# A change to a kernel

A Trainium2 kernel in raw Bass. Each change is traced through the code before it is run; then its result is given, and at the end why.

## The inputs

The reference program's inputs, by name, type and shape:

~~~text
x: float32 [6250, 256]
src: int32 [100000]
dst: int32 [100000]
edge_attr_3: float32 [100000, 3]
L0_gnn_W: float32 [256, 256]
L0_gnn_a_src: float32 [8, 32]
L0_gnn_a_dst: float32 [8, 32]
L0_gnn_edge_W: float32 [256, 3]
L0_gnn_edge_b: float32 [256]
L0_gnn_bias: float32 [256]
L0_mix_w_norm1: float32 [256]
L0_mix_w_qkv: float32 [256, 768]
L0_mix_w_out: float32 [256, 256]
L0_mix_b_out: float32 [256]
L0_mix_w_norm2: float32 [256]
L0_ffn_Wg: float32 [8, 256]
L0_ffn_bg: float32 [8]
L0_ffn_W1: float32 [8, 1024, 256]
L0_ffn_b1: float32 [8, 1024]
L0_ffn_W2: float32 [8, 256, 1024]
L0_ffn_b2: float32 [8, 256]
~~~

## The kernel

This version passes the check below. Parts that the changes do not touch are left out, as marked.

~~~python
from contextlib import ExitStack
import numpy as np
import concourse.bass as bass
from concourse import mybir
ALU = mybir.AluOpType
ACT = mybir.ActivationFunctionType
AX = mybir.AxisListType
F32 = mybir.dt.float32
BF16 = mybir.dt.bfloat16
I32 = mybir.dt.int32
P = 128
D = 256
KC = D // P
HEADS = 8
HD = D // HEADS
N = 6250
NT = 50
# ... lines 18 to 29 left out
SG = 4
# ... lines 31 to 34 left out
ATT_EPS = 1e-6
class Steps:
    def __init__(self, base=0):
        self.base, self.n = base, 0
# ... lines 39 to 57 stand in the diff
        block = ctx.enter_context(nc.Block())
        @block.gpsimd
        def _(pool):
            step = Steps()
            nc.gpsimd.memset(c.ident[:], 0.0).then_inc(pool_step, 1)
            pool.wait_ge(pool_step, step.last())
            nc.gpsimd.affine_select(out=c.ident[:], in_=c.ident[:], compare_op=ALU.not_equal, fill=1.0,
                                    base=0, pattern=[[-1, P]], channel_multiplier=1).then_inc(pool_step, 1)
            pool.wait_ge(pool_step, step.last())
            nc.gpsimd.tensor_copy(c.ident16[:], c.ident[:])
            nc.gpsimd.memset(c.ones[:], 1.0)
            nc.gpsimd.memset(c.minus_half[:], -0.5)
            nc.gpsimd.iota(c.lane16[:], [[1, P]], base=0, channel_multiplier=0,
                           allow_small_or_imprecise_dtypes=True)
def fold_weights(nc, c, W, WT, a_src, a_dst, w_norm1, w_qkv, wall):
    with ExitStack() as ctx:
        sb = lambda name, shape, dt=F32: ctx.enter_context(nc.sbuf_tensor(name, shape, dt))
        sem = semaphores(nc, ctx)
# ... lines 76 to 80 left out
        block = ctx.enter_context(nc.Block())
        @block.sync
        def _(sp):
            sp.dma_start(w_rows[:], W.rearrange("(c p) k -> p c k", p=P)).then_inc(weights_in, 16)
            sp.dma_start(wall[:, :, 0:D], WT.rearrange("(c p) n -> p c n", p=P)).then_inc(weights_in, 16)
            qkv = w_qkv.rearrange("(c p) n -> p c n", p=P)
            sp.dma_start(wall[:, :, COL_QK:COL_QK + 2 * D], qkv[:, :, 0:2 * D]).then_inc(weights_in, 16)
            sp.dma_start(wall[:, :, COL_V:COL_V + D], qkv[:, :, 2 * D:3 * D]).then_inc(weights_in, 16)
            sp.dma_start(norm1[:], w_norm1.rearrange("(c p) -> p c", p=P),
                         allow_slow_non_contiguous=True).then_inc(weights_in, 16)
            sp.wait_ge(att_zero, 1)
            for h in range(HEADS):
                rows = slice(HD * h % P, HD * h % P + HD)
                for j, a in enumerate((a_dst, a_src)):
                    sp.dma_start(att[rows, HD * h // P, j * HEADS + h:j * HEADS + h + 1],
                                 a[h, :].rearrange("(d o) -> d o", o=1),
                                 allow_slow_non_contiguous=True).then_inc(att_in, 16)
        @block.vector
        def _(dve):
            nc.vector.memset(att[:], 0.0).then_inc(att_zero, 1)
            dve.wait_ge(weights_in, 5 * 16)
            for k in range(KC):
                nc.vector.tensor_scalar(wall[:, k, COL_V:COL_S], wall[:, k, COL_V:COL_S], norm1[:, k:k + 1], None,
                                        ALU.mult).then_inc(scaled, 1)
            dve.wait_ge(folded, 1)
            nc.vector.tensor_copy(wall[:, :, COL_S:WALL], c.ps[0][:, 0:KC * 2 * HEADS].rearrange("p (k n) -> p k n", k=KC))
        @block.tensor
        def _(pe):
            pe.wait_ge(weights_in, 5 * 16)
            pe.wait_ge(att_in, 16 * 2 * HEADS)
            for k in range(KC):
                for m in range(KC):
                    last = nc.tensor.matmul(c.ps[0][:, k * 2 * HEADS:(k + 1) * 2 * HEADS],
                                            w_rows[:, m, k * P:(k + 1) * P], att[:, m, :],
                                            start=(m == 0), stop=(m == KC - 1))
            last.then_inc(folded, 1)
def wait_apart(eng, sem, value, passed):
    eng.wait_ge(sem, value)
    if not isinstance(value, int):
        eng.sem_inc(passed, 1)
def again(t, k):
    return not isinstance(t, int) or t >= k
def pipeline(eng, n, stages, unroll=2):
    far = max(lag for lag, _ in stages)
    def turn(T, r, j):
# ... lines 126 to 138 left out
def row_norms(nc, c, x, x_all, mean, rstd, r1):
    with ExitStack() as ctx:
        sb = lambda name, shape, dt=F32: ctx.enter_context(nc.sbuf_tensor(name, shape, dt))
        sem = semaphores(nc, ctx)
        CH = 5
# ... lines 144 to 146 left out
        x_in = [sem(f"x_in{n}") for n in range(CH)]
        step_sem, var_ready, rstd_ready, ms_ready = sem("norm_step"), sem("var_ready"), sem("rstd_ready"), sem("ms_ready")
        block = ctx.enter_context(nc.Block())
        @block.sync
        def _(sp):
            for n in range(CH):
                sp.dma_start(x_all[:, n * CT:(n + 1) * CT, :],
                             x[n * CT * P:(n + 1) * CT * P, :].rearrange("(t p) d -> p t d", p=P)).then_inc(x_in[n], 16)
        @block.vector
        def _(dve):
# ... lines 157 to 160 left out
            for n in range(CH):
                dve.wait_ge(x_in[n], 16)
# ... lines 163 to 181 left out
        def _(pool):
            power = c.minus_half[:].broadcast_to([P, NT])
            pool.wait_ge(var_ready, 2)
            nc.gpsimd.tensor_tensor(rstd[:], half[:], power, ALU.pow).then_inc(rstd_ready, 1)
            pool.wait_ge(ms_ready, 1)
            nc.gpsimd.tensor_tensor(r1[:], ms[:], power, ALU.pow)
def project_nodes(nc, c, x_all, mean, rstd, r1, wall, hparts, htab, stab, qtab, xntab):
    with ExitStack() as ctx:
        sb = lambda name, shape, dt=F32: ctx.enter_context(nc.sbuf_tensor(name, shape, dt))
        sem = semaphores(nc, ctx)
        R = 4
        xn, xT = sb("xn", [P, R, D]), sb("xT", [P, R, D])
# ... lines 194 to 198 left out
        xT_made, xT_ready, proj_made = sem("xT_made"), sem("xT_ready"), sem("proj_made")
# ... lines 200 to 206 left out
        block = ctx.enter_context(nc.Block())
        xT_ps = [c.ps[b][:, 0:D] for b in (0, 1)]
# ... lines 209 to 213 left out
        at = lambda buf, t: buf[:, bass.ds(t, 1)]
        @block.sync
        def _(sp):
            def store_xn(t, s, i):
                sp.wait_ge(xn_ready, t + 1)
                sp.dma_start(xntab[bass.ds(t * P, P), :], xn[:, s, :]).then_inc(xn_out[s], 16)
            def store(t, s, i):
# ... lines 221 to 233 left out
        def _(dve):
            def normalise(t, s, i):
                if again(t, R):
                    dve.wait_ge(xT_made, t - R + 1)
                    dve.wait_ge(xn_out[s], 16 * i)
                nc.vector.tensor_scalar(xn[:, s, :], at(x_all, t).rearrange("p o n -> p (o n)"),
                                        at(mean, t), at(rstd, t), ALU.subtract, ALU.mult).then_inc(xn_ready, 1)
# ... lines 241 to 285 left out
        def _(act):
            def copy_xT(t, s, i):
# ... lines 288 to 328 left out
def mix_nodes(nc, c, x, bias, w_out, b_out, w_norm2, qtab, xntab, ytab):
    with ExitStack() as ctx:
        sb = lambda name, shape, dt=F32: ctx.enter_context(nc.sbuf_tensor(name, shape, dt))
        sem = semaphores(nc, ctx)
        wo = sb("wo", [P, KC, D])
        rows_in = sb("rows_in", [P, 3, D])
        kv, mix, ksum = sb("kv", [P, KC, P]), sb("mix", [P, KC, D]), sb("ksum", [P, D])
        q, xn, xt = sb("q2", [P, 2, D]), sb("xn2", [P, 2, D]), sb("xt2", [P, 2, D])
        prod, qz = sb("prod", [P, 2, D]), sb("qz", [P, 2, D])
# ... lines 338 to 345 left out
        y_out = [sem(f"y_out{s}") for s in range(2)]
        prod_ready, dve_step = sem("prod_ready"), sem("dve_step3")
# ... lines 348 to 350 left out
        hb_ready, y_ready = sem("hb_ready"), sem("y_ready")
        block = ctx.enter_context(nc.Block())
# ... lines 353 to 359 left out
        def _(sp):
# ... lines 361 to 364 left out
            def load(t, s, i):
# ... lines 366 to 368 left out
                for buf, table in ((q, qtab), (xn, xntab), (xt, x)):
                    sp.dma_start(buf[:, s, :], table[bass.ds(t * P, P), :]).then_inc(tile_in[s], 16)
            def store(t, s, i):
                sp.wait_ge(y_ready, t + 1)
                sp.dma_start(ytab[bass.ds(t * P, P), :], y[:, s, :]).then_inc(y_out[s], 16)
            pipeline(sp, NT, [(0, load), (3, store)])
            for s in range(2):
                sp.wait_ge(y_out[s], 16 * (NT // 2))
        @block.gpsimd
        def _(pool):
            pool.wait_ge(setup_in, 4 * 16)
            pool.wait_ge(mix_ready, 1)
            def sums(t, s, i):
# ... lines 382 to 384 left out
                nc.gpsimd.tensor_tensor(prod[:, s, :], q[:, s, :], ksum[:], ALU.mult).then_inc(prod_ready, 1)
                nc.gpsimd.tensor_tensor(xn[:, s, :], xn[:, s, :], rows_in[:, 1, :], ALU.add)
                nc.gpsimd.tensor_tensor(xt[:, s, :], xt[:, s, :], rows_in[:, 0, :], ALU.add).then_inc(biased, 1)
            def norm(t, s, i):
                pool.wait_ge(h_ready, t + 1)
                if again(t, 2):
                    pool.wait_ge(y_ready, t - 1)
                    pool.wait_ge(y_out[s], 16 * i)
# ... lines 393 to 402 left out
        def _(dve):
# ... lines 404 to 412 left out
            def weigh(t, s, i):
                dve.wait_ge(prod_ready, t + 1)
                nc.vector.tensor_reduce(den[:, s, :], heads(prod[:, s, :]), AX.X, ALU.add).then_inc(dve_step, 1)
# ... lines 416 to 422 left out
                nc.vector.tensor_tensor(heads(qz[:, s, :]), heads(q[:, s, :]),
                                        z[:, s, :].unsqueeze(2).broadcast_to([P, HEADS, HD]),
                                        ALU.mult).then_inc(qz_ready, 1)
            def add_residual(t, s, i):
                dve.wait_ge(att_made, t + 1)
                if again(t, 2):
                    dve.wait_ge(y_ready, t - 1)
# ... lines 430 to 432 left out
            def finish(t, s, i):
# ... lines 434 to 438 left out
                nc.vector.tensor_tensor(y[:, s, :], y[:, s, :], h[:, s, :], ALU.add).then_inc(y_ready, 1)
# ... lines 440 to 466 left out
        def _(act):
            def copy_qT(t, s, i):
                act.wait_ge(qT_made, t + 1)
                if again(t, 2):
                    act.wait_ge(att_made, t - 1)
                nc.scalar.copy(qT[:, s, :], qT_ps[s]).then_inc(qT_ready, 1)
            def squares(t, s, i):
                act.wait_ge(h_ready, t + 1)
                if again(t, 2):
                    act.wait_ge(r2_ready, t - 1)
                nc.scalar.activation(junk[:, s, :], h[:, s, :], ACT.Square,
                                     accum_out=ss[:, s:s + 1]).then_inc(ss_ready, 1)
            pipeline(act, NT, [(0, copy_qT), (1, squares)])
def plan_steps(nc, c, dst_t, src_t, attr_t, edge_w, wparts, dl, src, keys, blocks, block_row,
               attr_parts):
    with ExitStack() as ctx:
        sb = lambda name, shape, dt=F32: ctx.enter_context(nc.sbuf_tensor(name, shape, dt))
        sem = semaphores(nc, ctx)
# ... lines 485 to 488 left out
        count = sb("count", [P, NT])
# ... lines 490 to 499 left out
        block_i, tiles_i = sb("block_i", [P, SG], I32), sb("tiles_i", [P, SG, 2], I32)
        first_node = sb("first_node", [P, SG])
        dst_i, src_i = sb("dst_i", [P, 2 * SG, P], I32), sb("src_i", [P, 2 * SG, P], I32)
        dst_f, src_f = sb("dst_f", [P, 2 * SG, P]), sb("src_f", [P, 2 * SG, P])
        own = sb("own", [P, 2 * SG, P])
        attr = sb("attr", [P, 2 * SG, 4 * P])
        rest = sb("attr_rest", [P, 4 * P])
        split = sb("split", [P, SG, 3, 4, 2 * P], BF16)
# ... lines 508 to 515 stand in the diff
        @block.sync
        def _(sp):
            sp.dma_start(all_i[:], dst_t.rearrange("(p r) e -> p (r e)", p=COUNT_P)).then_inc(loaded, 16)
            sp.dma_start(ew[:], edge_w).then_inc(loaded, 16)
# ... lines 520 to 524 left out
            sp.wait_ge(blocks_ready, 1)
# ... lines 526 to 528 left out
            sp.dma_start(block_row[:], blocks).then_inc(stored, 16)
            for g in range(SG):
                sp.wait_ge(split_ready, g + 1)
# ... lines 532 to 537 left out
        def _(pool):
            nc.gpsimd.iota(pid[:], [[P, SG]], base=0, channel_multiplier=1,
                           allow_small_or_imprecise_dtypes=True).then_inc(iota_ready, 1)
            pool.wait_ge(tiles_ready, 1)
            for g in range(SG):
                for e in range(2):
                    at = bass.IndirectOffsetOnAxis(ap=tiles_i[:, g, e:e + 1], axis=0)
                    j = 2 * g + e
                    nc.gpsimd.indirect_dma_start(dst_i[:, j, :], None, dst_t, at).then_inc(tables_in, 16)
                    nc.gpsimd.indirect_dma_start(src_i[:, j, :], None, src_t, at).then_inc(tables_in, 16)
                    nc.gpsimd.indirect_dma_start(attr[:, j, :], None, attr_t, at).then_inc(attr_in, 16)
        @block.vector
        def _(dve):
# ... lines 551 to 592 left out
            dve.wait_ge(iota_ready, 1)
# ... lines 594 to 607 left out
            V.tensor_copy(block_i[:], block_f[:]).then_inc(blocks_ready, 1)
            done(V.tensor_copy(tiles_i[:, :, 0], tile_f[:]))
            done(V.tensor_scalar(tile_f[:], tile_f[:], 1.0, None, ALU.add))
            V.tensor_copy(tiles_i[:, :, 1], tile_f[:]).then_inc(tiles_ready, 1)
            done(V.tensor_scalar(first_node[:], block_f[:], float(P), None, ALU.mult))
            dve.wait_ge(tables_in, 4 * SG * 16)
            done(V.tensor_copy(dst_f[:], dst_i[:]))
            V.tensor_copy(src_f[:], src_i[:]).then_inc(fields_ready, 1)
            for g in range(SG):
# ... lines 617 to 622 left out
                V.scalar_tensor_tensor(out=own_g, in0=dst_g, scalar=first_node[:, g:g + 1], in1=own_g,
                                       op0=ALU.add, op1=ALU.mult).then_inc(fields_ready, 1)
# ... lines 625 to 631 left out
            dve.wait_ge(attr_in, 2 * SG * 16)
            for g in range(SG):
# ... lines 634 to 642 left out
                dve.sem_inc(split_ready, 1)
        @block.tensor
        def _(pe):
            pe.wait_ge(counted, NT)
            nc.tensor.matmul(c.ps[0][:, 0:NT], c.ones[0:COUNT_P, :], part[:], start=True, stop=True
                             ).then_inc(summed, 1)
            pe.wait_ge(fields_ready, 1 + SG)
            for g in range(SG):
                if g >= 2:
                    pe.wait_ge(taken, g - 1)
                for j, field in enumerate((dst_f, src_f, own)):
                    for e in range(2):
                        last = nc.tensor.transpose(c.ps[1 + 3 * (g % 2) + j][:, e * P:(e + 1) * P],
                                                   field[:, 2 * g + e, :], c.ident[:])
                last.then_inc(turned, 1)
QUAD = 4
# ... lines 659 to 678 stand in the diff
            sem("enc_made"), sem("enc_ready"), sem("hdst_made"), sem("eprod_ready"))
        red_ready, sum_step, alpha_ready = sem("red_ready"), sem("sum_step"), sem("alpha_ready")
        block = ctx.enter_context(nc.Block())
        turn_ps = [c.ps[b][:, :].bitcast(BF16).rearrange("p (k e) -> p k e", k=TILES) for b in (0, 1)]
        enc_ps, hdst_ps = [c.ps[2], c.ps[3]], [c.ps[4], c.ps[5]]
        sdst_ps = [c.ps[b][:, 0:TILES * HEADS] for b in (6, 7)]
        @block.sync
        def _(sp):
            def load(q, s, i):
                if again(q, 2):
                    sp.wait_ge(enc_made, QUAD * (q - 1))
                for j in range(3):
                    sp.dma_start(att[12 * j:12 * j + 12, s, :],
                                 attr_parts[:, bass.ds(q * QUAD, QUAD), :].rearrange("c p e -> c (p e)")
                                 ).then_inc(att_in[s], 16)
            pipeline(sp, NQ, [(0, load)])
# ... lines 695 to 703 stand in the diff
                for k in range(TILES):
# ... lines 705 to 711 stand in the diff
                pe.wait_ge(onehot_ready, q + 1)
                if again(q, 2):
                    pe.wait_ge(onehotT_ready, q - 1)
                for k in range(TILES):
# ... lines 716 to 722 stand in the diff
                    pe.wait_ge(alpha_ready, q - 1)
                for k in range(QUAD):
                    u, b = q * QUAD + k, k % 2
                    if again(u, 2):
                        pe.wait_ge(enc_ready, u - 1)
# ... lines 728 to 732 left out
                    if again(u, 2):
                        pe.wait_ge(prod_ready, u - 1)
                    rows = lambda j, lo, hi: hparts[:, bass.ds(blk[k], 1), j, lo:hi].rearrange("p o n -> p (o n)")
                    for e in range(2):
                        t = 2 * k + e
                        for j in range(3):
                            nc.tensor.matmul(hdst_ps[b][:, e * D:(e + 1) * D], onehotT[:, s, t, :], rows(j, 0, D),
                                             start=(j == 0), stop=(j == 2))
                        for j in range(3):
# ... lines 742 to 748 stand in the diff
                act.wait_ge(turned, q + 1)
                if again(q, 2):
                    act.wait_ge(hdst_made, QUAD * (q - 1))
                nc.scalar.copy(onehotT[:, s, :, :], turn_ps[s]).then_inc(onehotT_ready, 1)
            def relu(q, s, i):
                for k in range(QUAD):
                    u, b = q * QUAD + k, k % 2
                    act.wait_ge(enc_made, u + 1)
# ... lines 757 to 763 stand in the diff
            def onehots(q, s, i):
                if again(q, 2):
# ... lines 766 to 797 stand in the diff
FAR = 1e30
assert RC * RANGES == 2 * NS
def softmax_numerators(nc, c, keys, alpha, a, key, cross):
    with ExitStack() as ctx:
        sb = lambda name, shape, dt=F32: ctx.enter_context(nc.sbuf_tensor(name, shape, dt))
        sem = semaphores(nc, ctx)
# ... lines 804 to 813 left out
        block = ctx.enter_context(nc.Block())
# ... lines 815 to 873 left out
        def _(dve):
# ... lines 875 to 923 left out
            V.tensor_tensor(a, a, top[:], ALU.mult).then_inc(exp_ready, 1)
def sum_messages(nc, c, htab, dl, src, block_row, alpha, acc):
    with ExitStack() as ctx:
        sb = lambda name, shape, dt=F32: ctx.enter_context(nc.sbuf_tensor(name, shape, dt))
# ... lines 928 to 934 stand in the diff
        block = ctx.enter_context(nc.Block())
        SB = 4
        sum_ps = [c.ps[b][:, 0:HX] for b in range(SB)]
        @block.gpsimd
        def _(pool):
            def gather(q, s, i):
                if again(q, 2):
                    pool.wait_ge(rows_in[s], 16 * TILES * i)
                    pool.wait_ge(sums_made, QUAD * (q - 1))
                nc.gpsimd.tensor_copy(stage[:, s, :], src[:, bass.ds(q * QUAD, QUAD), :].rearrange(
                    "p n e -> p (n e)")).then_inc(staged, 1)
                wait_apart(pool, staged, q + 1, c.passed)
                for k in range(TILES):
                    nc.gpsimd.indirect_dma_start(
                        msg[:, s, k, :], None, htab,
                        bass.IndirectOffsetOnAxis(ap=stage[:, s, k:k + 1], axis=0)).then_inc(rows_in[s], 16)
            pipeline(pool, NQ, [(0, gather)])
        @block.vector
        def _(dve):
            V = nc.vector
            V.memset(acc, 0.0).then_inc(acc_ready, 1)
            def weigh(q, s, i):
                if again(q, 2):
                    dve.wait_ge(sums_made, QUAD * (q - 1))
                for k in range(TILES):
                    last = V.tensor_scalar(
                        onehot[:, s, k, :], c.lane16[:],
                        dl[:, bass.ds(q * QUAD + k // 2, 1), k % 2:k % 2 + 1].rearrange("p a b -> p (a b)"),
                        None, ALU.is_equal)
                last.then_inc(onehot_ready, 1)
                dve.wait_ge(rows_in[s], 16 * TILES * (i + 1))
                for k in range(QUAD):
                    m = msg[:, s, 2 * k:2 * k + 2, :].rearrange("p e (h d) -> p (e h) d", h=HEADS)
                    w = alpha[:, bass.ds((q * QUAD + k) * 2 * HEADS, 2 * HEADS)]
# ... lines 969 to 975 stand in the diff
                    dve.wait_ge(sums_made, u + 1)
                    dve.wait_ge(acc_ready, u + 1)
                    V.tensor_tensor(rows, sum_ps[k % SB], rows, ALU.add).then_inc(acc_ready, 1)
            pipeline(dve, NQ, [(0, weigh), (1, accumulate)])
# ... lines 980 to 998 left out
EXPERTS = 8
HIDDEN = 1024
HIC = HIDDEN // P
TOPK = 2
MT = (TOPK * N + EXPERTS * (P - 1)) // P
BW = HIDDEN + D
def finish_nodes(nc, c, acc, ytab, x1tab, gate_w, gate_b, biases, normed, scores, bias_parts):
    with ExitStack() as ctx:
        sb = lambda name, shape, dt=F32: ctx.enter_context(nc.sbuf_tensor(name, shape, dt))
        sem = semaphores(nc, ctx)
        gw, gb = sb("gw", [P, KC, EXPERTS]), sb("gb", [P, EXPERTS])
        bias, bias_rest = sb("bias", [EXPERTS, BW]), sb("bias_rest", [EXPERTS, BW])
# ... lines 1011 to 1016 left out
        y_in = [sem(f"y7_in{s}") for s in range(2)]
# ... lines 1018 to 1021 left out
        block = ctx.enter_context(nc.Block())
# ... lines 1023 to 1025 left out
        at = lambda buf, t: buf[:, bass.ds(t, 1), :].rearrange("p o n -> p (o n)")
        @block.sync
        def _(sp):
            sp.dma_start(gw[:], gate_w.rearrange("(c p) n -> p c n", p=P)).then_inc(consts_in, 16)
            sp.dma_start(gb[:], gate_b.rearrange("(o d) -> o d", o=1).broadcast_to([P, EXPERTS])).then_inc(consts_in, 16)
            sp.dma_start(bias[:], biases).then_inc(consts_in, 16)
            def load(t, s, i):
                if again(t, 2):
                    sp.wait_ge(x1_ready, t - 1)
                sp.dma_start(y[:, s, :], ytab[bass.ds(t * P, P), :]).then_inc(y_in[s], 16)
            def store(t, s, i):
                sp.wait_ge(x1_ready, t + 1)
                sp.dma_start(x1tab[bass.ds(t * P, P), :], x1[:, s, :]).then_inc(x1_out[s], 16)
# ... lines 1039 to 1065 left out
        def _(dve):
            V = nc.vector
            def add_graph(t, s, i):
# ... lines 1069 to 1073 left out
                V.tensor_tensor(heads(part[:, s, :]), heads(acc[:, bass.ds(t, 1), 0:D].rearrange("p o n -> p (o n)")),
                                rec[:, s, :].unsqueeze(2).broadcast_to([P, HEADS, HD]), ALU.mult).then_inc(dve_step, 1)
                dve.wait_ge(dve_step, 4 * t + 3)
                dve.wait_ge(y_in[s], 16 * (i + 1))
# ... lines 1078 to 1084 left out
            def norm(t, s, i):
# ... lines 1086 to 1089 left out
                V.tensor_scalar(fixed[:, s, :], x1[:, s, :], mv[:, s, 0:1], rstd[:, s:s + 1],
                                ALU.subtract, ALU.mult).then_inc(normed_ready, 1)
# ... lines 1092 to 1099 left out
        def _(pe):
            pe.wait_ge(consts_in, 48)
            def turn(t, s, i):
# ... lines 1103 to 1119 left out
        def _(act):
            def copy_nT(t, s, i):
                act.wait_ge(turned, t + 1)
                if again(t, 2):
                    act.wait_ge(gate_made, t - 1)
                nc.scalar.copy(nT[:, s, :], nT_ps[s]).then_inc(nT_ready, 1)
            pipeline(act, NN, [(0, copy_nT)])
def route(nc, c, scores, normed, xs, probs, slots, expert_row):
    with ExitStack() as ctx:
        sb = lambda name, shape, dt=F32: ctx.enter_context(nc.sbuf_tensor(name, shape, dt))
        sem = semaphores(nc, ctx)
        zeros = sb("zeros", [P, D])
        top, at = sb("top8", [P, NN, 8]), sb("at8", [P, NN, 8], mybir.dt.uint32)
# ... lines 1133 to 1138 left out
        both16, before = sb("both16", [P, NN * EXPERTS], BF16), sb("before", [P, P], BF16)
        ones16 = sb("ones16", [P, P], BF16)
        place, total, running = (sb(n, [P, NN, EXPERTS]) for n in ("place", "total", "running"))
        nrows, ntiles, tend, tstart = (sb(n, [P, EXPERTS]) for n in ("nrows", "ntiles", "tend", "tstart"))
        ntiles_i = sb("ntiles_i", [P, EXPERTS], I32)
        zero = sb("zero8", [P, NN])
        tile_id, passed = sb("tile_id", [P, MT]), sb("passed", [P, MT, EXPERTS])
        expert_f = sb("expert_f", [P, MT])
        slot_f = sb("slot_f", [P, TOPK, NN])
# ... lines 1148 to 1155 stand in the diff
            sp.wait_ge(iota_ready, 1)
            sp.dma_start(xs.rearrange("(p r) d -> p r d", p=P),
                         zeros[:].unsqueeze(1).broadcast_to([P, MT, D])).then_inc(zeroed, 16)
        @block.gpsimd
        def _(pool):
            nc.gpsimd.memset(zeros[:], 0.0).then_inc(iota_ready, 1)
# ... lines 1162 to 1165 left out
            nc.gpsimd.memset(ones16[:], 1.0).then_inc(iota_ready, 1)
            pool.wait_ge(iota_ready, 2)
            nc.gpsimd.affine_select(out=before[:], in_=ones16[:], compare_op=ALU.is_gt, fill=0.0, base=0,
                                    pattern=[[1, P]], channel_multiplier=-1).then_inc(iota_ready, 1)
            pool.wait_ge(slots_ready, 1)
            pool.wait_ge(zeroed, 16)
            for t in range(NN):
                rows = P if t < LAST else LAST_ROWS
                for j in range(TOPK):
                    nc.gpsimd.indirect_dma_start(
                        xs, bass.IndirectOffsetOnAxis(ap=slots[0:rows, j, t:t + 1], axis=0),
                        normed[0:rows, t, :], None).then_inc(scattered, 16)
            pool.wait_ge(scattered, 16 * TOPK * NN)
        @block.scalar
        def _(act):
            act.wait_ge(gap_ready, 1)
            nc.scalar.activation(gap[:], gap[:], ACT.Exp).then_inc(exp_ready, 1)
        @block.tensor
        def _(pe):
            pe.wait_ge(both_ready, 1)
            pe.wait_ge(iota_ready, 3)
            nc.tensor.matmul(c.ps[0][:, 0:NN * EXPERTS], before[:], both16[:], start=True, stop=True)
            nc.tensor.matmul(c.ps[1][:, 0:NN * EXPERTS], ones16[:], both16[:], start=True, stop=True
                             ).then_inc(ranked, 1)
        @block.vector
        def _(dve):
# ... lines 1192 to 1207 left out
            dve.wait_ge(iota_ready, 3)
# ... lines 1209 to 1216 left out
            V.tensor_copy(both16[:], both[:].rearrange("p t e -> p (t e)")).then_inc(both_ready, 1)
            dve.wait_ge(ranked, 1)
# ... lines 1219 to 1237 left out
            V.tensor_copy(slots[:], slot_f[:]).then_inc(slots_ready, 1)
            done(V.tensor_tensor(passed[:], tstart[:].unsqueeze(1).broadcast_to([P, MT, EXPERTS]),
                                 tile_id[:].unsqueeze(2).broadcast_to([P, MT, EXPERTS]), ALU.is_le))
            done(V.tensor_reduce(expert_f[:], passed[:], AX.X, ALU.add))
            done(V.tensor_scalar(expert_f[:], expert_f[:], -1.0, None, ALU.add))
            V.tensor_copy(expert_row[:], expert_f[0:1, :])
def run_experts(nc, c, xs, ys, w1t, w2t, bias_parts, expert_row):
    with ExitStack() as ctx:
        sb = lambda name, shape, dt=F32: ctx.enter_context(nc.sbuf_tensor(name, shape, dt))
        sem = semaphores(nc, ctx)
# ... lines 1248 to 1259 stand in the diff
        xT_ps = [c.ps[0][:, 0:D], c.ps[7][:, 0:D]]
        h_ps, hT_ps = [c.ps[1], c.ps[2]], [c.ps[3], c.ps[4]]
        y_ps = [c.ps[5][:, 0:D], c.ps[6][:, 0:D]]
        @block.sync
        def _(sp):
            for e in range(EXPERTS):
                sp.dma_start(w1[:, e], w1t[e].rearrange("(c p) n -> p c n", p=P)).then_inc(weights_in, 16)
# ... lines 1267 to 1281 stand in the diff
            pe.wait_ge(ones_ready, 1)
            def turn_x(t, s, i):
                pe.wait_ge(x_in[s], 16 * (i + 1))
# ... lines 1285 to 1291 stand in the diff
            def hidden(t, s, i):
                e = expert(t)
                pe.wait_ge(xT_ready, t + 1)
                for n in range(2):
                    lo = n * 512
# ... lines 1297 to 1303 stand in the diff
                                     bias[:, bass.ds(e, 1), lo:lo + 512].rearrange("p o n -> p (o n)"),
                                     start=False, stop=True).then_inc(h_made, 1)
            def turn_h(t, s, i):
                for n in range(2):
# ... lines 1308 to 1310 left out
                    for k in range(4):
                        lo = (4 * n + k) * P
                        last = nc.tensor.transpose(hT_ps[n][:, k * P:(k + 1) * P], h[:, lo:lo + P], c.ident[:])
                    last.then_inc(hT_made, 1)
            def output(t, s, i):
                e = expert(t)
                if again(t, 2):
                    pe.wait_ge(y_ready, t - 1)
# ... lines 1319 to 1344 stand in the diff
            def copy_hT(t, s, i):
                for n in range(2):
                    dve.wait_ge(hT_made, 2 * t + n + 1)
                    if again(t, 1):
                        dve.wait_ge(y_made, t)
# ... lines 1350 to 1359 stand in the diff
        sem = semaphores(nc, ctx)
# ... lines 1361 to 1367 stand in the diff
        rows = lambda t: P if t < LAST else LAST_ROWS
        @block.sync
        def _(sp):
            for t in range(NN + 1):
                if t < NN:
                    if t >= R:
                        sp.wait_ge(out_done[t % R], 16 * (t // R))
                    sp.dma_start(x1[0:rows(t), t % R, :], x1tab[t * P:t * P + rows(t), :]).then_inc(x1_in[t % R], 16)
                if t >= 1:
                    o = t - 1
                    sp.wait_ge(x1_in[o % R], 16 * (o // R + 1))
                    sp.wait_ge(summed, o + 1)
                    sp.dma_start(out[o * P:o * P + rows(o), :], x1[0:rows(o), o % R, :]).then_inc(out_done[o % R], 16)
            for s in range(R):
                sp.wait_ge(out_done[s], 16 * len(range(s, NN, R)))
        @block.gpsimd
        def _(pool):
            for t in range(NN):
                if t >= R:
                    pool.wait_ge(summed, t - R + 1)
                    pool.wait_ge(y_in[t % R], 32 * (t // R))
                for j in range(TOPK):
                    nc.gpsimd.indirect_dma_start(
                        y[0:rows(t), t % R, j, :], None, ys,
                        bass.IndirectOffsetOnAxis(ap=slots[0:rows(t), j, t:t + 1], axis=0)).then_inc(y_in[t % R], 16)
        @block.vector
        def _(dve):
            for t in range(NN):
                s, r = t % R, rows(t)
                dve.wait_ge(x1_in[s], 16 * (t // R + 1))
                dve.wait_ge(y_in[s], 32 * (t // R + 1))
                for j, sem_ in enumerate((first, summed)):
                    if j == 1:
                        dve.wait_ge(first, t + 1)
                    nc.vector.scalar_tensor_tensor(out=x1[0:r, s, :], in0=y[0:r, s, j, :],
                                                   scalar=probs[0:r, j, t:t + 1], in1=x1[0:r, s, :],
                                                   op0=ALU.mult, op1=ALU.add).then_inc(sem_, 1)
class Shared:
    pass
def build(nc, io):
    with ExitStack() as ctx:
        sb = lambda name, shape, dt=F32: ctx.enter_context(nc.sbuf_tensor(name, shape, dt))
        dram = lambda name, shape, dt=F32: nc.dram_tensor(name, shape, dt, kind="Internal").ap()
        c = Shared()
        c.ps = [ctx.enter_context(nc.psum_tensor(f"bank{b}", [P, 512], F32)) for b in range(8)]
# ... lines 1413 to 1418 stand in the diff
        qtab, xntab = dram("qtab", [NP, D]), dram("xntab", [NP, D])
        ytab = dram("ytab", [NP, D])
        build_constants(nc, c)
        block_row = sb("block_row", [1, SG * P], I32)
        probs, slots = sb("probs", [P, TOPK, NN]), sb("slots", [P, TOPK, NN], I32)
        expert_row = sb("expert_row", [1, MT], I32)
        edge_ctx = ctx.enter_context(ExitStack())
        sb = lambda name, shape, dt=F32: edge_ctx.enter_context(nc.sbuf_tensor(name, shape, dt))
        dl, src, keys = sb("dl", [P, NS, 2]), sb("src", [P, NS, 2], I32), sb("keys", [P, NS, 2])
        blocks = dram("blocks", [1, SG * P], I32)
# ... lines 1429 to 1495 left out
~~~

## The check

Each version is built for the chip and then run in the instruction-level simulator with its race detector on. The run must end, and the outputs must be finite and agree with the reference within bounds. A version can fail by a data race, a semaphore race, a deadlock, NaN or inf, wrong values, a read of memory that it has not written, or a refusal by the build. The simulator fills memory that was never written with NaN and refuses most reads of bytes that still belong to an earlier tile.

## Change 1, to the kernel above

~~~diff
--- before.py
+++ after.py
@@ -39,19 +39,24 @@
     def last(self):
         self.n += 1
         return self.base + self.n
+def clear_after(nc, ctx, used):
+    def clear():
+        with nc.Block() as block:
+            @block.gpsimd
+            def _(pool):
+                for s in used:
+                    pool.sem_clear(s)
+    ctx.callback(clear)
 def semaphores(nc, ctx):
     made = []
     def sem(name):
         made.append(ctx.enter_context(nc.semaphore(name)))
         return made[-1]
-    def clear():
-        with nc.Block() as block:
-            @block.gpsimd
-            def _(pool):
-                for s in made:
-                    pool.sem_clear(s)
-    ctx.callback(clear)
+    clear_after(nc, ctx, made)
     return sem
+def gather_semaphores(nc, ctx, c, n):
+    clear_after(nc, ctx, c.gathered[:n])
+    return c.gathered[:n]
 def build_constants(nc, c):
     with ExitStack() as ctx:
         pool_step = semaphores(nc, ctx)("pool_step")
@@ -508,8 +513,9 @@
         ew, ew_rest = sb("ew", [4, D]), sb("ew_rest", [4, D])
         ew_parts = sb("ew_parts", [4, 3, D], BF16)
         loaded, step_sem, counted, summed = sem("loaded"), sem("plan_step"), sem("counted"), sem("summed")
-        tiles_ready, blocks_ready, tables_in = sem("tiles_ready"), sem("blocks_ready"), sem("tables_in")
-        iota_ready, attr_in, split_ready = sem("iota_ready"), sem("attr_in"), sem("split_ready")
+        tiles_ready, blocks_ready = sem("tiles_ready"), sem("blocks_ready")
+        tables_in, attr_in = gather_semaphores(nc, ctx, c, 2)
+        iota_ready, split_ready = sem("iota_ready"), sem("split_ready")
         fields_ready, turned, taken, stored = sem("fields_ready"), sem("turned"), sem("taken"), sem("stored")
         ew_ready, wparts_in = sem("ew_ready"), sem("wparts_in")
         block = ctx.enter_context(nc.Block())
@@ -659,20 +665,22 @@
 TILES = 2 * QUAD
 NQ = NS // QUAD
 assert NS % QUAD == 0
-def load_blocks(eng, block_row, q):
-    return [eng.value_load(block_row[0:1, bass.ds(q * QUAD + k, 1)], min_val=0, max_val=NT - 1)
-            for k in range(QUAD)]
+def load_blocks(nc, eng, block_row, q):
+    _, blocks = nc.values_load_multi_w_load_instructions(block_row[0:1, bass.ds(q * QUAD, QUAD)], engines=[eng],
+                                                         min_val=0, max_val=NT - 1)
+    return blocks
 def score_edges(nc, c, wparts, hparts, stab, attr_parts, dl, src, block_row, alpha):
     with ExitStack() as ctx:
         sb = lambda name, shape, dt=F32: ctx.enter_context(nc.sbuf_tensor(name, shape, dt))
         sem = semaphores(nc, ctx)
         att = sb("att_cols", [36, 2, QUAD * 2 * P], BF16)
         onehot, onehotT = sb("onehot", [P, 2, TILES, P], BF16), sb("onehotT", [P, 2, TILES, P], BF16)
-        stage, ssrc = sb("src_stage", [P, 2, TILES], I32), sb("ssrc", [P, 2, TILES, HEADS])
+        R = 4
+        stage, ssrc = sb("src_stage", [P, R, TILES], I32), sb("ssrc", [P, R, TILES, HEADS])
         enc, prod = sb("enc", [P, 2, 2 * D]), sb("eprod", [P, 2, 2 * D])
         red = sb("red", [P, 2, TILES, HEADS])
         att_in = [sem(f"attr_in{s}") for s in range(2)]
-        ssrc_in = [sem(f"ssrc_in{s}") for s in range(2)]
+        ssrc_in = gather_semaphores(nc, ctx, c, R)
         staged, onehot_ready, turned, onehotT_ready = (
             sem("staged"), sem("onehot_ready"), sem("onehot_turned"), sem("onehotT_ready"))
         enc_made, enc_ready, hdst_made, prod_ready = (
@@ -695,9 +703,9 @@
         @block.gpsimd
         def _(pool):
             def gather(q, s, i):
-                if again(q, 2):
+                if again(q, R):
                     pool.wait_ge(ssrc_in[s], 16 * TILES * i)
-                    pool.wait_ge(alpha_ready, q - 1)
+                    pool.wait_ge(alpha_ready, q - R + 1)
                 nc.gpsimd.tensor_copy(stage[:, s, :], src[:, bass.ds(q * QUAD, QUAD), :].rearrange(
                     "p n e -> p (n e)")).then_inc(staged, 1)
                 wait_apart(pool, staged, q + 1, c.passed)
@@ -705,7 +713,7 @@
                     nc.gpsimd.indirect_dma_start(
                         ssrc[:, s, k, :], None, stab,
                         bass.IndirectOffsetOnAxis(ap=stage[:, s, k:k + 1], axis=0)).then_inc(ssrc_in[s], 16)
-            pipeline(pool, NQ, [(0, gather)])
+            pipeline(pool, NQ, [(0, gather)], R)
         @block.tensor
         def _(pe):
             def turn(q, s, i):
@@ -716,7 +724,7 @@
                     last = nc.tensor.transpose(turn_ps[s][:, k, :], onehot[:, s, k, :], c.ident16[:])
                 last.then_inc(turned, 1)
             def expand(q, s, i):
-                blk = load_blocks(pe, block_row, q)
+                blk = load_blocks(nc, mybir.EngineType.PE, block_row, q)
                 pe.wait_ge(att_in[s], 48 * (i + 1))
                 pe.wait_ge(onehotT_ready, q + 1)
                 if again(q, 2):
@@ -742,7 +750,7 @@
                             last = nc.tensor.matmul(sdst_ps[s][:, t * HEADS:(t + 1) * HEADS], onehotT[:, s, t, :],
                                                     rows(j, D, HX), start=(j == 0), stop=(j == 2))
                     last.then_inc(hdst_made, 1)
-            pipeline(pe, NQ, [(0, turn), (1, expand)])
+            pipeline(pe, NQ, [(1, expand), (0, turn)])
         @block.scalar
         def _(act):
             def copy_onehotT(q, s, i):
@@ -757,7 +765,7 @@
                     if again(u, 2):
                         act.wait_ge(prod_ready, u - 1)
                     nc.scalar.activation(enc[:, b, :], enc_ps[b][:], ACT.Relu).then_inc(enc_ready, 1)
-            pipeline(act, NQ, [(0, copy_onehotT), (1, relu)])
+            pipeline(act, NQ, [(1, relu), (0, copy_onehotT)])
         @block.vector
         def _(dve):
             V = nc.vector
@@ -766,32 +774,36 @@
                     dve.wait_ge(turned, q - 1)
                 for k in range(TILES):
                     last = V.tensor_scalar(
-                        onehot[:, s, k, :], c.lane16[:],
+                        onehot[:, s % 2, k, :], c.lane16[:],
                         dl[:, bass.ds(q * QUAD + k // 2, 1), k % 2:k % 2 + 1].rearrange("p a b -> p (a b)"),
                         None, ALU.is_equal)
                 last.then_inc(onehot_ready, 1)
             def score(q, s, i):
-                for k in range(QUAD):
-                    u, b = q * QUAD + k, k % 2
-                    dve.wait_ge(enc_ready, u + 1)
-                    dve.wait_ge(hdst_made, u + 1)
-                    if again(u, 2):
-                        dve.wait_ge(red_ready, u - 1)
-                    V.tensor_tensor(prod[:, b, :], hdst_ps[b][:], enc[:, b, :], ALU.mult).then_inc(prod_ready, 1)
-                    dve.wait_ge(prod_ready, u + 1)
-                    V.tensor_reduce(red[:, s, 2 * k:2 * k + 2, :],
-                                    prod[:, b, :].rearrange("p (e h d) -> p e h d", e=2, h=HEADS), AX.X, ALU.add
-                                    ).then_inc(red_ready, 1)
+                for k in range(QUAD + 1):
+                    if k < QUAD:
+                        u, b = q * QUAD + k, k % 2
+                        dve.wait_ge(enc_ready, u + 1)
+                        dve.wait_ge(hdst_made, u + 1)
+                        if again(u, 2):
+                            dve.wait_ge(red_ready, u - 1)
+                        V.tensor_tensor(prod[:, b, :], hdst_ps[b][:], enc[:, b, :], ALU.mult).then_inc(prod_ready, 1)
+                    if k > 0:
+                        u, b = q * QUAD + k - 1, (k - 1) % 2
+                        dve.wait_ge(prod_ready, u + 1)
+                        V.tensor_reduce(red[:, s % 2, 2 * k - 2:2 * k, :],
+                                        prod[:, b, :].rearrange("p (e h d) -> p e h d", e=2, h=HEADS), AX.X, ALU.add
+                                        ).then_inc(red_ready, 1)
+            def close(q, s, i):
                 dve.wait_ge(red_ready, QUAD * (q + 1))
-                r = red[:, s, :, :].rearrange("p k h -> p (k h)")
-                V.tensor_tensor(r, sdst_ps[s], r, ALU.add).then_inc(sum_step, 1)
+                r = red[:, s % 2, :, :].rearrange("p k h -> p (k h)")
+                V.tensor_tensor(r, sdst_ps[s % 2], r, ALU.add).then_inc(sum_step, 1)
                 dve.wait_ge(sum_step, 2 * q + 1)
                 dve.wait_ge(ssrc_in[s], 16 * TILES * (i + 1))
                 V.tensor_tensor(r, r, ssrc[:, s, :, :].rearrange("p k h -> p (k h)"), ALU.add).then_inc(sum_step, 1)
                 dve.wait_ge(sum_step, 2 * q + 2)
                 V.scalar_tensor_tensor(out=alpha[:, bass.ds(q * TILES * HEADS, TILES * HEADS)], in0=r, scalar=0.2,
                                        in1=r, op0=ALU.mult, op1=ALU.max).then_inc(alpha_ready, 1)
-            pipeline(dve, NQ, [(0, onehots), (1, score)])
+            pipeline(dve, NQ, [(2, close), (0, onehots), (1, score)], R)
 RANGES = P // HEADS
 RC = 2 * NS // RANGES
 RL = RC * P
@@ -928,7 +940,7 @@
         sem = semaphores(nc, ctx)
         onehot = sb("onehot32", [P, 2, TILES, P])
         stage, msg = sb("src_stage2", [P, 2, TILES], I32), sb("msg", [P, 2, TILES, D])
-        rows_in = [sem(f"msg_in{s}") for s in range(2)]
+        rows_in = gather_semaphores(nc, ctx, c, 2)
         staged, onehot_ready, msg_ready, sums_made = (
             sem("staged2"), sem("onehot32_ready"), sem("msg_ready"), sem("sums_made"))
         acc_ready = sem("acc_ready")
@@ -969,7 +981,7 @@
                     V.tensor_tensor(m, m, w.unsqueeze(2).broadcast_to([P, 2 * HEADS, HD]), ALU.mult
                                     ).then_inc(msg_ready, 1)
             def accumulate(q, s, i):
-                blk = load_blocks(dve, block_row, q)
+                blk = load_blocks(nc, mybir.EngineType.DVE, block_row, q)
                 for k in range(QUAD):
                     u = q * QUAD + k
                     rows = acc[:, bass.ds(blk[k], 1), :].rearrange("p o n -> p (o n)")
@@ -1148,8 +1160,8 @@
         picked = sb("picked", [P, NN, EXPERTS])
         iota_ready, step_sem, zeroed, gap_ready, exp_ready = (
             sem("route_iota"), sem("route_step"), sem("xs_zeroed"), sem("gap_ready"), sem("exp8_ready"))
-        both_ready, ranked, slots_ready, scattered = (
-            sem("both_ready"), sem("ranked"), sem("slots_ready"), sem("scattered"))
+        both_ready, ranked, slots_ready = sem("both_ready"), sem("ranked"), sem("slots_ready")
+        scattered, = gather_semaphores(nc, ctx, c, 1)
         block = ctx.enter_context(nc.Block())
         @block.sync
         def _(sp):
@@ -1248,12 +1260,13 @@
         w1, w2 = sb("w1", [P, EXPERTS, KC, HIDDEN]), sb("w2", [P, EXPERTS, HIC, D])
         bias = sb("bias_rows", [3, EXPERTS, BW], BF16)
         ones16 = sb("ones3", [3, P], BF16)
-        x, xT = sb("x9", [P, 2, D]), sb("x9T", [P, 2, D])
+        R = 4
+        x, xT = sb("x9", [P, R, D]), sb("x9T", [P, 2, D])
         h, hT = sb("h9", [P, HIDDEN]), sb("h9T", [P, HIDDEN])
-        y = sb("y9", [P, 2, D])
+        y = sb("y9", [P, R, D])
         weights_in, ones_ready = sem("experts_in"), sem("ones3_ready")
-        x_in = [sem(f"x9_in{s}") for s in range(2)]
-        y_out = [sem(f"y9_out{s}") for s in range(2)]
+        x_in = [sem(f"x9_in{s}") for s in range(R)]
+        y_out = [sem(f"y9_out{s}") for s in range(R)]
         xT_made, xT_ready, h_made, h_ready = sem("x9T_made"), sem("x9T_ready"), sem("h9_made"), sem("h9_ready")
         hT_made, hT_ready, y_made, y_ready = sem("h9T_made"), sem("h9T_ready"), sem("y9_made"), sem("y9_ready")
         block = ctx.enter_context(nc.Block())
@@ -1267,15 +1280,15 @@
                 sp.dma_start(w2[:, e], w2t[e].rearrange("(c p) n -> p c n", p=P)).then_inc(weights_in, 16)
             sp.dma_start(bias[:], bias_parts).then_inc(weights_in, 16)
             def load(t, s, i):
-                if again(t, 2):
-                    sp.wait_ge(xT_made, t - 1)
+                if again(t, R):
+                    sp.wait_ge(xT_made, t - R + 1)
                 sp.dma_start(x[:, s, :], xs[bass.ds(t * P, P), :]).then_inc(x_in[s], 16)
             def store(t, s, i):
                 sp.wait_ge(y_ready, t + 1)
                 sp.dma_start(ys[bass.ds(t * P, P), :], y[:, s, :]).then_inc(y_out[s], 16)
-            pipeline(sp, MT, [(0, load), (2, store)])
-            for s in range(2):
-                sp.wait_ge(y_out[s], 16 * ((MT + 1 - s) // 2))
+            pipeline(sp, MT, [(0, load), (R - 1, store)], R)
+            for s in range(R):
+                sp.wait_ge(y_out[s], 16 * len(range(s, MT, R)))
         @block.tensor
         def _(pe):
             pe.wait_ge(weights_in, 16 * (2 * EXPERTS + 1))
@@ -1285,7 +1298,7 @@
                 if again(t, 2):
                     pe.wait_ge(xT_ready, t - 1)
                 for k in range(KC):
-                    last = nc.tensor.transpose(xT_ps[s][:, k * P:(k + 1) * P], x[:, s, k * P:(k + 1) * P], c.ident[:])
+                    last = nc.tensor.transpose(xT_ps[s % 2][:, k * P:(k + 1) * P], x[:, s, k * P:(k + 1) * P], c.ident[:])
                 last.then_inc(xT_made, 1)
             def expert(t):
                 return pe.value_load(expert_row[0:1, bass.ds(t, 1)], min_val=0, max_val=EXPERTS - 1)
@@ -1297,7 +1310,7 @@
                     if again(t, 1):
                         pe.wait_ge(h_ready, 2 * t - 1 + n)
                     for k in range(KC):
-                        nc.tensor.matmul(h_ps[n][:], xT[:, s, k * P:(k + 1) * P],
+                        nc.tensor.matmul(h_ps[n][:], xT[:, s % 2, k * P:(k + 1) * P],
                                          w1[:, bass.ds(e, 1), k, lo:lo + 512].rearrange("p o n -> p (o n)"),
                                          start=(k == 0), stop=False)
                     nc.tensor.matmul(h_ps[n][:], ones16[:],
@@ -1319,26 +1332,26 @@
                 for k in range(HIC):
                     if k % 4 == 0:
                         pe.wait_ge(hT_ready, 2 * t + k // 4 + 1)
-                    nc.tensor.matmul(y_ps[s], hT[:, k * P:(k + 1) * P],
+                    nc.tensor.matmul(y_ps[s % 2], hT[:, k * P:(k + 1) * P],
                                      w2[:, bass.ds(e, 1), k, :].rearrange("p o n -> p (o n)"),
                                      start=(k == 0), stop=False)
-                nc.tensor.matmul(y_ps[s], ones16[:], bias[:, bass.ds(e, 1), HIDDEN:BW].rearrange("p o n -> p (o n)"),
+                nc.tensor.matmul(y_ps[s % 2], ones16[:], bias[:, bass.ds(e, 1), HIDDEN:BW].rearrange("p o n -> p (o n)"),
                                  start=False, stop=True).then_inc(y_made, 1)
-            pipeline(pe, MT, [(0, turn_x), (2, turn_h), (1, hidden), (2, output)])
+            pipeline(pe, MT, [(0, turn_x), (2, turn_h), (1, hidden), (2, output)], R)
         @block.scalar
         def _(act):
             def copy_xT(t, s, i):
                 act.wait_ge(xT_made, t + 1)
                 if again(t, 2):
                     act.wait_ge(h_made, 2 * (t - 1))
-                nc.scalar.copy(xT[:, s, :], xT_ps[s]).then_inc(xT_ready, 1)
+                nc.scalar.copy(xT[:, s % 2, :], xT_ps[s % 2]).then_inc(xT_ready, 1)
             def relu(t, s, i):
                 for n in range(2):
                     act.wait_ge(h_made, 2 * t + n + 1)
                     if again(t, 1):
                         act.wait_ge(hT_made, 2 * t - 1 + n)
                     nc.scalar.activation(h[:, n * 512:(n + 1) * 512], h_ps[n][:], ACT.Relu).then_inc(h_ready, 1)
-            pipeline(act, MT, [(0, copy_xT), (1, relu)])
+            pipeline(act, MT, [(0, copy_xT), (1, relu)], R)
         @block.vector
         def _(dve):
             nc.vector.memset(ones16[:], 1.0).then_inc(ones_ready, 1)
@@ -1350,10 +1363,10 @@
                     nc.vector.tensor_copy(hT[:, n * 512:(n + 1) * 512], hT_ps[n][:]).then_inc(hT_ready, 1)
             def copy_y(t, s, i):
                 dve.wait_ge(y_made, t + 1)
-                if again(t, 2):
+                if again(t, R):
                     dve.wait_ge(y_out[s], 16 * i)
-                nc.vector.tensor_copy(y[:, s, :], y_ps[s]).then_inc(y_ready, 1)
-            pipeline(dve, MT, [(0, copy_hT), (0, copy_y)])
+                nc.vector.tensor_copy(y[:, s, :], y_ps[s % 2]).then_inc(y_ready, 1)
+            pipeline(dve, MT, [(0, copy_hT), (0, copy_y)], R)
 def combine(nc, c, x1tab, ys, probs, slots, out):
     with ExitStack() as ctx:
         sb = lambda name, shape, dt=F32: ctx.enter_context(nc.sbuf_tensor(name, shape, dt))
@@ -1361,7 +1374,7 @@
         R = 3
         x1, y = sb("x1_last", [P, R, D]), sb("y_last", [P, R, TOPK, D])
         x1_in = [sem(f"x1_in{s}") for s in range(R)]
-        y_in = [sem(f"y_in{s}") for s in range(R)]
+        y_in = gather_semaphores(nc, ctx, c, R)
         out_done = [sem(f"out_done{s}") for s in range(R)]
         first, summed = sem("first_added"), sem("both_added")
         block = ctx.enter_context(nc.Block())
@@ -1413,6 +1426,7 @@
         c.ident, c.ident16 = sb("ident", [P, P]), sb("ident16", [P, P], BF16)
         c.ones = sb("ones", [P, P])
         c.minus_half = sb("minus_half", [P, 1])
+        c.gathered = [ctx.enter_context(nc.semaphore(f"gathered{s}")) for s in range(4)]
         c.passed = ctx.enter_context(nc.semaphore("passed"))
         c.lane16 = sb("lane16", [P, P], BF16)
         htab, stab = dram("htab", [NP, D]), dram("stab", [NP, HEADS])
~~~

### Trace

1. Hunks in order.
 - `clear_after` is factored out of `semaphores`, and `gather_semaphores` hands out `c.gathered[:n]` with its own clear.
 - plan_steps: `tables_in, attr_in` become gathered 0 and 1.
 - `load_blocks` loads four values in one call.
 - score_edges: `stage`, `ssrc` and `ssrc_in` go to R = 4 slots. Pool and DVE unroll 4. PE and ACT reverse their stage order. The reduce is skewed by one, and `close` becomes a stage at lag 2.
 - sum_messages, route and combine take gathered semaphores 2, 1 and 3.
 - run_experts: `x`, `y`, `x_in`, `y_out` get 4 slots, the store lag is 3, and `s % 2` is used for `xT`, `xT_ps`, `y_ps`.
 - build: four `gathered{s}` semaphores.

2. Can a shared gathered semaphore carry a count into the next phase, or be cleared with a DMA in flight? plan_steps issues 4·2·2 = 16 table gathers, and `dve.wait_ge(tables_in, 4 * SG * 16)` waits for 256. There are 8 attr gathers and `attr_in` is waited at 128. In route the pool itself waits `16 * TOPK * NN`. In combine DVE waits `32 * (t // R + 1)` for every t, and each t has two gathers. In sum_messages `weigh` waits `16 * TILES * (i + 1)` for every q. In score_edges `close` waits the same for its slot. The Trainium skill's DMA page says only the full count means the data landed; each of these waits is for the full count. The callback is registered before `nc.Block()` is entered, so the ExitStack leaves the work block first and clears after it, the position the old clear had. Largest n is 4, and the list holds 4.

3. Are the names bound in time? `c.gathered` is set before `build_constants(nc, c)`. Every user has `c` as a parameter. Slices of 2, 4, 2, 1 and 3 match their unpackings and indices, with `scattered, =` taking a one-element list. In `load_blocks` both printed callers pass `nc` and an engine type. The access is `block_row[0:1, ds(q*4, 4)]`: for q = 0 columns 0..3, the same as the four old loads. The builder call's inside is not visible; its result is used as a list of four.

4. score_edges, pool. q = 0..3 fill slots 0..3 without waiting. q = 4, s = 0, i = 1 waits `ssrc_in[0] >= 128`, which is gather 0 landed, and `alpha_ready >= 1`, which is close(0). q = 9, s = 1, i = 2 waits 256 and alpha_ready 6 = close(5), the previous user of slot 1. The offsets `stage[:, s, :]` are thus free too, and `staged` still counts one per q. `ssrc_in[s]` never has two rounds outstanding, so no wait is met by a mixed count. Do DVE's s and i agree with the pool's? Both pass R = 4, giving q mod 4 and q div 4; lines 126 to 138 are left out, but lag 3 at unroll 2 already works in mix_nodes.

5. DVE turn T runs close(T-2), onehots(T), score(T-1). Score trips for q = 0: k=0 product 0; k=1 product 1, wait prod_ready 1, reduce 0; k=2 waits red_ready 1, product 2, reduce 1; k=3 waits red_ready 2, product 3, reduce 2; k=4 reduce 3 into `red[:, 0, 6:8]`. The next q = 1, k=0, u=4 waits red_ready 3, already issued. No wait asks for an instruction later in the same queue. The slice `2 * k - 2:2 * k` covers 0:2 to 6:8.

6. Is `red` overwritten before close reads it? score(q) writes `red[q % 2]` in turn q+1; close(q-2) is in turn q. The order is more than issue order: expand(q) waits `alpha_ready, q - 1`, which is close(q-2) complete, and score(q) waits `hdst_made`. For q = 2: alpha_ready 1, closed. close(q) itself waits `red_ready, QUAD * (q + 1)`, all four reduces. Its `sum_step` values 2q+1 and 2q+2 remain consecutive since closes run in order.

7. Does the longer life of `sdst_ps` collide in PSUM? The PSUM page makes any same-bank, same-quadrant access by two engines at the same time an error. PE may be in expand(1), which writes bank 7, and expand(2), the next on bank 6, stops at `alpha_ready >= 1`. That is incremented after close(0)'s last instruction, which waits for sum_step. Bank 6 is quiet.

8. Does delaying alpha_ready close a cycle with the reversed PE and ACT orders? PE turn T: expand(T-1), turn(T). ACT: relu(T-1), copy(T). Take T = 5. expand(4) needs onehotT_ready 5, copy(4) in ACT turn 4, and alpha_ready 3, close(2) in DVE turn 4. It also needs prod_ready of score(4) for banks, in DVE turn 5. DVE turn 5 begins with close(3), whose reduces were in turn 4, then onehots(5), which waits `turned >= 4`, turn(3). score(4) then meets expand(4) and relu(4) step by step. turn(5) follows expand(4) and needs onehot_ready 6, issued before score(4). copy(5) waits hdst_made 16, expand(3). close(3) needs gather(3), and gather(3) asks nothing late; gather(7) needs close(3). At T = 0 only turn, copy and onehots run on PE, ACT and DVE; the end turns NQ and NQ+1 have score(NQ-1), then close(NQ-1) with no new partner. The graph runs forward.

9. Are the other two-slot buffers still right? `onehot[:, s % 2]` with s = q mod 4 gives q mod 2, what PE reads at unroll 2. onehots(q) waits turned q-1, the transpose of q-2. `onehotT` slot reuse at copy(q) waits `QUAD * (q - 1)`. prod and enc keep red_ready u-1 and prod_ready u-1. Rows of `att` keep unroll 2 on both SP and PE.

10. run_experts. MT = 13516 // 128 = 105. Load t = 4 waits xT_made 1, turn_x(0). t = 104, s = 0 waits 101, turn_x(100). store(t) is in turn t+3 after load(t+3), which needs only xT_made t. copy_y(4), i = 1, waits `y_out[0] >= 16`, store(0), issued in SP turn 3, before anything from tile 4. SP turn 3 needs load(3), free, and y_ready 1. For tile 50 the store of 46 is in turn 49, whose load needs turn_x(45). No cycle. Final waits: s = 0 has 27 tiles, the others 26, totalling 105.

11. Two-bank indices there: `xT_ps[s % 2]` is banks 0 and 7 in turn_x and copy_xT, with xT_ready t-1 before reuse; `xT[:, s % 2]` is read by hidden and rewritten after h_made 2(t-1), i.e. hidden(t-2) done. `y_ps[s % 2]` agrees in output and copy_y, with `y_ready, t - 1` guarding reuse. The guards `again(t, R)` are true in a register loop, so its first trip must have t >= 4. A static lead of at least one unroll gives this; the start rule is among the hidden lines.

12. Space: `x` and `y` grow by 2 KiB each, `ssrc` by 512 bytes and `stage` by 64; the phase totals cannot be formed. Operands keep their memories: gathers go to SBUF, and PSUM reads stay on DVE and ACT.

13. Weighing: slots, counts and bank reuse all close. The riskiest new access is close(q) reading `sdst_ps[s % 2]` a turn late; `pe.wait_ge(alpha_ready, q - 1)` closes it. The remaining doubt is in the unseen `pipeline` body and the multi-value load. A pass is the forecast.

Verdict before the run: it passes the check (chance of passing: 85 in 100).

### Result

The version failed with a semaphore race.

~~~text
SemaphoreRace: Pool (I-6214) drains, which waits for semaphore $100 gathered0 to reach 3840, the software DGE's count for the DMAs it queued on it, but the semaphore is at 3584 after being decremented or cleared without a dma_reset: on hardware Pool is still waiting (dma_reset the semaphore before clearing it).
~~~

## Trying a fix

The message says Pool's drain waits for `gathered0` to reach 3840, the count the software DGE holds for DMAs queued on it, while the semaphore stands at 3584. In `plan_steps`, `tables_in` is `gathered0`: 16 gathers of 16 make 256. `clear_after` then runs `pool.sem_clear(s)`, which zeroes the semaphore and not that count. `score_edges` takes it again as `ssrc_in[0]`; 3584 is 28 rounds of 8 gathers, and 256 + 3584 = 3840. The line that sets it off is `return c.gathered[:n]`, which hands every phase the same semaphores. The repair must never queue gathers on a semaphore cleared after earlier ones. No printed line shows how `dma_reset` is called, so `gather_semaphores` hands out disjoint ones: 2 + 4 + 2 + 1 + 3 = 12. That mends all five callers.

~~~diff
--- before.py
+++ after.py
@@ -56,6 +56,7 @@
     return sem
 def gather_semaphores(nc, ctx, c, n):
-    clear_after(nc, ctx, c.gathered[:n])
-    return c.gathered[:n]
+    taken, c.gathered = c.gathered[:n], c.gathered[n:]
+    clear_after(nc, ctx, taken)
+    return taken
 def build_constants(nc, c):
     with ExitStack() as ctx:
@@ -1427,5 +1428,5 @@
         c.ones = sb("ones", [P, P])
         c.minus_half = sb("minus_half", [P, 1])
-        c.gathered = [ctx.enter_context(nc.semaphore(f"gathered{s}")) for s in range(4)]
+        c.gathered = [ctx.enter_context(nc.semaphore(f"gathered{s}")) for s in range(12)]
         c.passed = ctx.enter_context(nc.semaphore("passed"))
         c.lane16 = sb("lane16", [P, P], BF16)
~~~

Each gathered semaphore now serves one phase, so its value and the software DGE's count both start from zero there, and the drain finds them equal. The clear afterwards has no later gather to upset. Eight more semaphores are held. A list of 12 suffices if each phase is built once, which is likely but rests on left-out lines. The phases after `score_edges` may still hide a second fault; a pass is likelier than not. Chance of passing: 82 in 100.

The patched version passed the check.

The run confirms that 12 disjoint semaphores satisfy the check; the patched version was not run on a chip. The patch cures the fault and adds no order, but gives up the sharing of four semaphores between phases. It leaves the clears without a `dma_reset` in place; no gather is queued on a gathered semaphore after its clear. "The repair must never queue gathers on a semaphore cleared after earlier ones" is too strong: the message also allows a `dma_reset` before the clear. That one build of each phase is enough was guessed; it held.

## Why change 1 failed

The rule that decides the case is the message's: clearing a semaphore does not reset the count that the software DGE keeps for it, so a semaphore on which DMAs issued from GpSimd are queued again after a clear needs that count reset too, for which the message names a `dma_reset` before that clear. The Trainium skill's DMA page asks for a dedicated semaphore that is 0 at first DMA use. Before the change each phase made its gather semaphores under its own names, which likely kept gathers off any that an earlier phase had cleared; how those semaphores were numbered is not printed. The message says that on hardware Pool is still waiting; this was not run on a chip.

The trace in hindsight. Step 2 went wrong. It asked whether a shared semaphore could "carry a count into the next phase", and closed on full-count waits and on a clear that stands at "the position the old clear had". The full-count waits hold, and the clear does come after the work block, but the step took the semaphore's value for the only state; the software DGE's own total was left out. Step 13 carried the error on: it said that "slots, counts and bank reuse all close" and placed the remaining doubt in `pipeline` and the multi-value load, not in the shared semaphores.

The old clear also came after the work block, but over semaphores that each phase made under its own name, such as `tables_in` and `ssrc_in0`. The change put `c.gathered[:n]` there, so index 0 is queued on, cleared and queued on again. Asking what else remembered the gathers of `plan_steps` would have pointed at the fault; the exact rule comes from the message.

The slot counts of step 4 and the store counts of step 10 hold, and the patched version leaves them as they were.

To carry over. When a semaphore for DMAs issued from GpSimd is cleared or decremented and then takes such DMAs again, check its value against the software DGE's own running count, not only whether the waits saw the full value.
